# Rebalancing ACT, DVE and PE work in the fused attention and expert kernel: softmax scaling, second-layer decay set-up, weight refill slots, early V projection and tail gate order

A Trainium2 kernel in raw Bass, reviewed for correctness before it was run.

## The reference

~~~python
import numpy as np
import jax
import jax.numpy as jnp
def _softmax(x, axis=-1):
    return jax.nn.softmax(x, axis=axis)
def _gelu(x):
    return jax.nn.gelu(x, approximate=True)
def _silu(x):
    return jax.nn.silu(x)
def _sigmoid(x):
    return jax.nn.sigmoid(x)
def _layernorm(x, axis=-1, eps=1e-05):
    m = jnp.mean(x, axis=axis, keepdims=True)
    v = jnp.var(x, axis=axis, keepdims=True)
    return (x - m) / jnp.sqrt(v + eps)
def _scatter_add(tgt, idx, src, axis=0):
    return tgt.at[idx].add(src)
def _segment_sum(src, seg, n):
    return jax.ops.segment_sum(src, seg, n)
kernel_name = 'mk_adaln_attn_ffn_d1_seqx_r8_47e517'
def setup_inputs(seed: int=0):
    np.random.seed(seed)
    _w = jnp.asarray
    def _rec_inputs():
        import jax
        import jax.numpy as jnp
        _rk = jax.random.key(seed)
        x = -0.000125 + 0.9999 * jax.random.normal(jax.random.fold_in(_rk, 1), (4, 256, 256), jnp.float32)
        _lenS = 256 - jax.random.randint(jax.random.fold_in(_rk, 7), (4,), 0, max(1, 256 // 4) + 1, jnp.int32)
        _lenS2 = 256 - jax.random.randint(jax.random.fold_in(_rk, 8), (4,), 0, max(1, 256 // 4) + 1, jnp.int32)
        fside_BxSxS_0 = -1.52775e-05 + 0.999936 * jax.random.normal(jax.random.fold_in(_rk, 11), (4, 256, 256), jnp.float32)
        cond_512 = -5.03954e-05 + 1.00559 * jax.random.normal(jax.random.fold_in(_rk, 12), (4, 64), jnp.float32)
        return (x, fside_BxSxS_0, cond_512)
    x, fside_BxSxS_0, cond_512 = _rec_inputs()
    def _L0_cond_setup():
        import jax, jax.numpy as jnp
        from jax import lax
        import numpy as np
        B, T, C, TD = (8, 256, 256, 64)
        def _bi_wkv(r, k, v, w, u, time_emb):
            tf = jax.nn.sigmoid(jnp.sum(time_emb, axis=-1))[:, None, None]
            decay = jnp.exp(-jnp.exp(w.astype(jnp.float32)))[None, :] * (0.5 + 0.5 * tf[:, :, 0])
            kf = k.astype(jnp.float32)
            vf = v.astype(jnp.float32)
            ek = jnp.exp(jnp.minimum(kf, 30.0))
            ekv = ek * vf
            def step(carry, x):
                a, b = carry
                ekv_t, ek_t = x
                a = a * decay + ekv_t
                b = b * decay + ek_t
                return ((a, b), (a, b))
            ekv_t = jnp.swapaxes(ekv, 0, 1)
            ek_t = jnp.swapaxes(ek, 0, 1)
            init = (jnp.zeros_like(decay), jnp.zeros_like(decay))
            _, (nf, df) = lax.scan(step, init, (ekv_t, ek_t))
            _, (nb, db) = lax.scan(step, init, (ekv_t, ek_t), reverse=True)
            nf = jnp.swapaxes(nf, 0, 1)
            df = jnp.swapaxes(df, 0, 1)
            nb = jnp.swapaxes(nb, 0, 1)
            db = jnp.swapaxes(db, 0, 1)
            euk = jnp.exp(jnp.minimum(u.astype(jnp.float32)[None, None, :] + kf, 30.0))
            num = nf + nb - ekv + euk * vf
            den = df + db - ek + euk
            base = jax.nn.sigmoid(r.astype(jnp.float32)) * (num / jnp.maximum(den, 1e-08))
            out = base * (0.8 + 0.2 * tf)
            return out.astype(r.dtype)
        key = jax.random.key(seed)
        ks = jax.random.split(key, 6)
        return {'r': jax.random.normal(ks[0], (B, T, C), dtype=jnp.float32), 'k': jax.random.normal(ks[1], (B, T, C), dtype=jnp.float32), 'v': jax.random.normal(ks[2], (B, T, C), dtype=jnp.float32), 'w': jax.random.normal(ks[3], (C,), dtype=jnp.float32), 'u': jax.random.normal(ks[4], (C,), dtype=jnp.float32), 'time_emb': jax.random.normal(ks[5], (B, TD), dtype=jnp.float32)}
    _L0_cond_all = _L0_cond_setup()
    _L0_cond_in = {k: v for k, v in _L0_cond_all.items() if k in ('w', 'u')}
    del _L0_cond_all
    def _L0_attn_setup():
        import jax, jax.numpy as jnp
        import numpy as np
        key = jax.random.key(seed)
        ks = jax.random.split(key, 5)
        B, S, D = (1, 512, 256)
        H, Dh = (16, 128)
        scale = 1.0 / np.sqrt(D).astype(np.float32)
        return {'x': jax.random.normal(ks[0], (B, S, D), dtype=jnp.float32), 'W_K': jax.random.normal(ks[1], (H, Dh, D), dtype=jnp.float32) * scale, 'W_Q': jax.random.normal(ks[2], (H, Dh, D), dtype=jnp.float32) * scale, 'W_V': jax.random.normal(ks[3], (H, Dh, D), dtype=jnp.float32) * scale, 'W_O': jax.random.normal(ks[4], (D, H * Dh), dtype=jnp.float32) * scale}
    _L0_attn_all = _L0_attn_setup()
    _L0_attn_in = {k: v for k, v in _L0_attn_all.items() if k in ('W_K', 'W_Q', 'W_V', 'W_O')}
    del _L0_attn_all
    def _L0_cond2_setup():
        import jax, jax.numpy as jnp
        from jax import lax
        import numpy as np
        B, T, C, TD = (8, 256, 256, 64)
        def _bi_wkv(r, k, v, w, u, time_emb):
            tf = jax.nn.sigmoid(jnp.sum(time_emb, axis=-1))[:, None, None]
            decay = jnp.exp(-jnp.exp(w.astype(jnp.float32)))[None, :] * (0.5 + 0.5 * tf[:, :, 0])
            kf = k.astype(jnp.float32)
            vf = v.astype(jnp.float32)
            ek = jnp.exp(jnp.minimum(kf, 30.0))
            ekv = ek * vf
            def step(carry, x):
                a, b = carry
                ekv_t, ek_t = x
                a = a * decay + ekv_t
                b = b * decay + ek_t
                return ((a, b), (a, b))
            ekv_t = jnp.swapaxes(ekv, 0, 1)
            ek_t = jnp.swapaxes(ek, 0, 1)
            init = (jnp.zeros_like(decay), jnp.zeros_like(decay))
            _, (nf, df) = lax.scan(step, init, (ekv_t, ek_t))
            _, (nb, db) = lax.scan(step, init, (ekv_t, ek_t), reverse=True)
            nf = jnp.swapaxes(nf, 0, 1)
            df = jnp.swapaxes(df, 0, 1)
            nb = jnp.swapaxes(nb, 0, 1)
            db = jnp.swapaxes(db, 0, 1)
            euk = jnp.exp(jnp.minimum(u.astype(jnp.float32)[None, None, :] + kf, 30.0))
            num = nf + nb - ekv + euk * vf
            den = df + db - ek + euk
            base = jax.nn.sigmoid(r.astype(jnp.float32)) * (num / jnp.maximum(den, 1e-08))
            out = base * (0.8 + 0.2 * tf)
            return out.astype(r.dtype)
        key = jax.random.key(seed)
        ks = jax.random.split(key, 6)
        return {'r': jax.random.normal(ks[0], (B, T, C), dtype=jnp.float32), 'k': jax.random.normal(ks[1], (B, T, C), dtype=jnp.float32), 'v': jax.random.normal(ks[2], (B, T, C), dtype=jnp.float32), 'w': jax.random.normal(ks[3], (C,), dtype=jnp.float32), 'u': jax.random.normal(ks[4], (C,), dtype=jnp.float32), 'time_emb': jax.random.normal(ks[5], (B, TD), dtype=jnp.float32)}
    _L0_cond2_all = _L0_cond2_setup()
    _L0_cond2_in = {k: v for k, v in _L0_cond2_all.items() if k in ('w', 'u')}
    del _L0_cond2_all
    def _L0_ffn_setup():
        import jax, jax.numpy as jnp
        import numpy as np
        B, S, D, E, TOPK = (4, 256, 256, 8, 2)
        key = jax.random.key(seed)
        k1, k2, k3 = jax.random.split(key, 3)
        x = jax.random.normal(k1, (B, S, D), dtype=jnp.float32)
        gate_w = jax.random.normal(k2, (E, D), dtype=jnp.float32) * 0.02
        expert_w = jax.random.normal(k3, (E, D, D), dtype=jnp.float32) / np.sqrt(D)
        expert_b = jnp.zeros((E, D), dtype=jnp.float32)
        return {'x': x, 'gate_w': gate_w, 'expert_w': expert_w, 'expert_b': expert_b}
    _L0_ffn_all = _L0_ffn_setup()
    _L0_ffn_in = {k: v for k, v in _L0_ffn_all.items() if k in ('gate_w', 'expert_w', 'expert_b')}
    del _L0_ffn_all
    return {'x': x, 'fside_BxSxS_0': fside_BxSxS_0, 'cond_512': cond_512, 'L0_cond_w': _L0_cond_in['w'], 'L0_cond_u': _L0_cond_in['u'], 'L0_attn_W_K': _L0_attn_in['W_K'], 'L0_attn_W_Q': _L0_attn_in['W_Q'], 'L0_attn_W_V': _L0_attn_in['W_V'], 'L0_attn_W_O': _L0_attn_in['W_O'], 'L0_cond2_w': _L0_cond2_in['w'], 'L0_cond2_u': _L0_cond2_in['u'], 'L0_ffn_gate_w': _L0_ffn_in['gate_w'], 'L0_ffn_expert_w': _L0_ffn_in['expert_w'], 'L0_ffn_expert_b': _L0_ffn_in['expert_b']}
def reference(x, fside_BxSxS_0, cond_512, L0_cond_w, L0_cond_u, L0_attn_W_K, L0_attn_W_Q, L0_attn_W_V, L0_attn_W_O, L0_cond2_w, L0_cond2_u, L0_ffn_gate_w, L0_ffn_expert_w, L0_ffn_expert_b):
    import jax
    import jax.numpy as jnp
    def _L0_cond_ref(r, k, v, w, u, time_emb):
        import jax, jax.numpy as jnp
        from jax import lax
        import numpy as np
        B, T, C, TD = (8, 256, 256, 64)
        def _bi_wkv(r, k, v, w, u, time_emb):
            tf = jax.nn.sigmoid(jnp.sum(time_emb, axis=-1))[:, None, None]
            decay = jnp.exp(-jnp.exp(w.astype(jnp.float32)))[None, :] * (0.5 + 0.5 * tf[:, :, 0])
            kf = k.astype(jnp.float32)
            vf = v.astype(jnp.float32)
            ek = jnp.exp(jnp.minimum(kf, 30.0))
            ekv = ek * vf
            def step(carry, x):
                a, b = carry
                ekv_t, ek_t = x
                a = a * decay + ekv_t
                b = b * decay + ek_t
                return ((a, b), (a, b))
            ekv_t = jnp.swapaxes(ekv, 0, 1)
            ek_t = jnp.swapaxes(ek, 0, 1)
            init = (jnp.zeros_like(decay), jnp.zeros_like(decay))
            _, (nf, df) = lax.scan(step, init, (ekv_t, ek_t))
            _, (nb, db) = lax.scan(step, init, (ekv_t, ek_t), reverse=True)
            nf = jnp.swapaxes(nf, 0, 1)
            df = jnp.swapaxes(df, 0, 1)
            nb = jnp.swapaxes(nb, 0, 1)
            db = jnp.swapaxes(db, 0, 1)
            euk = jnp.exp(jnp.minimum(u.astype(jnp.float32)[None, None, :] + kf, 30.0))
            num = nf + nb - ekv + euk * vf
            den = df + db - ek + euk
            base = jax.nn.sigmoid(r.astype(jnp.float32)) * (num / jnp.maximum(den, 1e-08))
            out = base * (0.8 + 0.2 * tf)
            return out.astype(r.dtype)
        return _bi_wkv(r, k, v, w, u, time_emb)
    def _L0_attn_ref(x, W_K, W_Q, W_V, W_O):
        import jax, jax.numpy as jnp
        import numpy as np
        b, pos, d_model = x.shape
        d_head = W_K.shape[1]
        k = jnp.einsum('ihd,bpd->biph', W_K, x)
        q = jnp.einsum('ihd,bpd->biph', W_Q, x)
        v = jnp.einsum('ihd,bpd->biph', W_V, x)
        scores = jnp.einsum('biph,biqh->biqp', k, q)
        mask = jnp.tril(jnp.ones((pos, pos), dtype=x.dtype))
        masked = scores * mask - jnp.float32(10000000000.0) * (1.0 - mask)
        attn = jax.nn.softmax(masked / jnp.sqrt(jnp.float32(d_head)), axis=-1)
        z = jnp.einsum('biqp,biph->biqh', attn, v)
        z_flat = jnp.transpose(z, (0, 2, 1, 3)).reshape(b, pos, -1)
        out = jnp.einsum('df,bqf->bqd', W_O, z_flat)
        return out
    def _L0_cond2_ref(r, k, v, w, u, time_emb):
        import jax, jax.numpy as jnp
        from jax import lax
        import numpy as np
        B, T, C, TD = (8, 256, 256, 64)
        def _bi_wkv(r, k, v, w, u, time_emb):
            tf = jax.nn.sigmoid(jnp.sum(time_emb, axis=-1))[:, None, None]
            decay = jnp.exp(-jnp.exp(w.astype(jnp.float32)))[None, :] * (0.5 + 0.5 * tf[:, :, 0])
            kf = k.astype(jnp.float32)
            vf = v.astype(jnp.float32)
            ek = jnp.exp(jnp.minimum(kf, 30.0))
            ekv = ek * vf
            def step(carry, x):
                a, b = carry
                ekv_t, ek_t = x
                a = a * decay + ekv_t
                b = b * decay + ek_t
                return ((a, b), (a, b))
            ekv_t = jnp.swapaxes(ekv, 0, 1)
            ek_t = jnp.swapaxes(ek, 0, 1)
            init = (jnp.zeros_like(decay), jnp.zeros_like(decay))
            _, (nf, df) = lax.scan(step, init, (ekv_t, ek_t))
            _, (nb, db) = lax.scan(step, init, (ekv_t, ek_t), reverse=True)
            nf = jnp.swapaxes(nf, 0, 1)
            df = jnp.swapaxes(df, 0, 1)
            nb = jnp.swapaxes(nb, 0, 1)
            db = jnp.swapaxes(db, 0, 1)
            euk = jnp.exp(jnp.minimum(u.astype(jnp.float32)[None, None, :] + kf, 30.0))
            num = nf + nb - ekv + euk * vf
            den = df + db - ek + euk
            base = jax.nn.sigmoid(r.astype(jnp.float32)) * (num / jnp.maximum(den, 1e-08))
            out = base * (0.8 + 0.2 * tf)
            return out.astype(r.dtype)
        return _bi_wkv(r, k, v, w, u, time_emb)
    def _L0_ffn_ref(x, gate_w, expert_w, expert_b):
        import jax, jax.numpy as jnp
        import numpy as np
        B, S, D, E, TOPK = (4, 256, 256, 8, 2)
        batch_shape = x.shape[:-1]
        xf = x.reshape(-1, x.shape[-1])
        T = xf.shape[0]
        logits = jnp.einsum('td,ed->te', xf, gate_w)
        top_w, top_i = jax.lax.top_k(logits, TOPK)
        top_w = jax.nn.softmax(top_w.astype(jnp.float32), axis=-1).astype(x.dtype)
        gates = jnp.zeros((T, logits.shape[-1]), dtype=x.dtype)
        gates = gates.at[jnp.arange(T)[:, None], top_i].set(top_w)
        y = jnp.einsum('td,edo->eto', xf, expert_w) + expert_b[:, None, :]
        out = jnp.einsum('te,eto->to', gates, y)
        return out.reshape(*batch_shape, -1)
    x = x + _L0_attn_ref(_L0_cond_ref(x, fside_BxSxS_0, fside_BxSxS_0, L0_cond_w, L0_cond_u, cond_512), L0_attn_W_K, L0_attn_W_Q, L0_attn_W_V, L0_attn_W_O)
    x = x + _L0_ffn_ref(_L0_cond2_ref(x, fside_BxSxS_0, fside_BxSxS_0, L0_cond2_w, L0_cond2_u, cond_512), L0_ffn_gate_w, L0_ffn_expert_w, L0_ffn_expert_b)
    return x
_drawn_inputs = setup_inputs
def setup_inputs(seed=0):
    import zlib
    import numpy as np
    out = dict(_drawn_inputs(seed))
    spreads = {'L0_ffn_expert_b': (0.0, 0.1)}
    factors = {}
    for name, (base, spread) in spreads.items():
        noise = np.random.default_rng([zlib.crc32(name.encode()), seed]).standard_normal(out[name].shape)
        drawn = base * np.exp(spread * noise) if base else spread * noise
        out[name] = jnp.asarray(drawn.astype(out[name].dtype))
    for name, factor in factors.items():
        out[name] = (out[name] * factor).astype(out[name].dtype)
    return out
~~~

## The kernel before

This version passed the check below.

Parts that the change does not touch are left out, as marked.

~~~python
import concourse.bass as bass
import concourse.mybir as mybir
from concourse.alu_op_type import AluOpType as ALU
ACT = mybir.ActivationFunctionType
AX = mybir.AxisListType
F32, F32R, U32 = mybir.dt.float32, mybir.dt.float32r, mybir.dt.uint32
P = 128
B, T, C = 4, 256, 256
TD = 64
H, DH = 16, 128
E = 8
CB = C // P
N = B * T
GROUPS, GH = 4, 4
TT = T // P
SLOT_Q, SLOT_K, SLOT_V, SLOT_O = range(4)
EXPERT_SLOTS = (SLOT_V, SLOT_Q, SLOT_K, SLOT_O)
SCALE = float(DH) ** -0.5
MASKED = -1e10
HUGE = 3.0e38
LIMIT = 30.0
EXP_LIMIT = 10686474581524.463
BLOCKS = [(g, b) for b in range(B) for g in (0, 1)] + [(g, b) for g in (2, 3) for b in range(B)]
UNITS = GH * len(BLOCKS)
LAST_BLOCK = [max(i for i, (g, _) in enumerate(BLOCKS) if g == group) for group in range(GROUPS)]
CONDS = [(b, w) for w in (0, 1) for b in range(B)]
COND_START = (None, None, 5, 13, 21, 29, 37, 45)
COND_DVE, COND_ACT, COND_POOL = (13, 13), (9, 7), (5, 5)
DVE_PLACES = {"min": (-3, "E"), "xd": (0, "M"), "xn": (1, "M"), "gd": (2, "M"), "gn": (3, "M"), "den": (4, "M"),
              "r0": (5, "M"), "r1": (6, "M"), "y": (7, "M")}
ACT_PLACES = {"exps": (-2, "E"), "sxd": (0, "E"), "sxn": (1, "E"), "e1": (2, "E"), "yhi": (7, "E")}
POOL_PLACES = {"ekv": -1, "clamp": 2, "den": 3, "eukv": 4, "num": 5, "y_low": 8}
DVE_FIRST = {"xd": (0, "M"), "xn": (0, "E"), "gd": (1, "M"), "gn": (1, "E"), "den": (2, "M"), "r0": (2, "E"), "r1": (3, "M"), "y": (4, "M")}
ACT_FIRST = {"sxd": (0, "E"), "sxn": (1, "M"), "e1": (1, "E"), "yhi": (4, "E")}
POOL_FIRST = {"ekv": 0, "clamp": 1, "den": 2, "eukv": 3, "num": 4, "y_low": 5}
REFILL = {1: (("qk", 0, -1), ("qk", 1, 0), ("v", 0, 1), ("qk", 2, 2), ("v", 1, 2), ("qk", 3, 3), ("o", 0, 5), ("o", 1, 8)),
          2: (("qk", 0, 25), ("qk", 1, 26), ("v", 0, 26), ("qk", 2, 27), ("v", 1, 27), ("qk", 3, 29), ("o", 0, 32), ("o", 1, 33)),
          3: (("qk", 0, 34), ("qk", 1, 35), ("qk", 2, 37), ("qk", 3, 40), ("v", 0, 41), ("v", 1, 42), ("o", 0, 43), ("o", 1, 45)),
          4: (("v", 0, 48), ("v", 1, 49), ("qk", 0, 50), ("qk", 1, 51), ("qk", 2, 52), ("qk", 3, 53), ("o", 0, 54), ("o", 1, 55))}
SHARES_ACT = (2, 3)
GATE_STEPS = 14
LOGITS_AT = {57: 0, 61: 1}
GATES_AT = {58: 0, 63: 1}
WARM = 5
def cond_base(n, per_kind):
    return sum(per_kind[CONDS[m][1]] for m in range(2 - n % 2, n, 2))
def build(nc, ctx, ap):
    def sb(name, shape, dt):
        return ctx.enter_context(nc.sbuf_tensor(name, shape, dt))
    def sem(name):
        return ctx.enter_context(nc.semaphore(name))
    xT = sb("xT", [P, B, CB, T], F32)
    fT = sb("fT", [P, B, CB, T], F32)
    wu = sb("wu", [P, 4, CB], F32)
    temb = sb("temb", [TD, B], F32)
    ones = sb("ones", [TD, P], F32)
    gate_w = sb("gate_w", [P, CB, E], F32)
    expert_b = sb("expert_b", [E, C], F32)
# ... lines 59 to 61 left out
    tf = sb("tf", [P, B], F32)
    tdec = sb("tdec", [P, B], F32)
    tout = sb("tout", [P, B], F32)
    thalf = sb("thalf", [P, B], F32)
    ew = sb("ew", [P, 2, CB], F32)
    decay = sb("decay", [P, 2, CB, B], F32)
    rest = sb("rest", [P, 2, CB, B], F32)
    tiles = sb("tiles", [P, 2, 7, CB, T], F32)
# ... lines 70 to 100 left out
    def ps(name):
        return ctx.enter_context(nc.psum_tensor(name, [P, 512], F32))
# ... lines 103 to 116 left out
    consts, const_step, ones_set, tsummed = sem("consts"), sem("const_step"), sem("ones_set"), sem("tsummed")
    pre_dve, pre_act = sem("pre_dve"), sem("pre_act")
    f_dve, f_act = sem("f_dve"), sem("f_act")
    c_dve, c_act, c_pool = ([sem(f"c_{n}{k}") for k in range(2)] for n in ("dve", "act", "pool"))
# ... lines 121 to 135 left out
    EK, EUK, EKV, XD, XN, GD, GN = range(7)
# ... lines 137 to 144 left out
    f_e1 = t0[:, XD]
    def w_view(t, kind, part):
        if kind == "qk":
            return t[:, SLOT_Q:SLOT_K + 1, :, part * DH:(part + 1) * DH]
        return t[:, SLOT_V if kind == "v" else SLOT_O, part]
    PARTS = {"qk": GH, "v": 2, "o": 2}
# ... lines 151 to 197 left out
    def _(pool):
# ... lines 199 to 202 left out
        pool.affine_select(out=identf[:], in_=identf[:], compare_op=ALU.not_equal, fill=1.0, base=0,
                           pattern=[[-1, P]], channel_multiplier=1).then_inc(consts, 1)
        pool.affine_select(out=negmask[:, 1], in_=negmask[:, 1], compare_op=ALU.is_ge, fill=MASKED, base=0,
                           pattern=[[-1, P]], channel_multiplier=1).then_inc(consts, 1)
        pool.memset(pT[:, :, :, 0:P].bitcast(F32), 0.0).then_inc(consts, 1)
        for e in range(E):
            pool.memset(iota[:, e:e + 1], float(e)).then_inc(consts, 1)
        def refill(kind, g, part):
            hi, lo = {"v": (whi_v, wlo_v), "qk": (whi_qk, wlo_qk), "o": (whi_o, wlo_o)}[kind]
            pool.wait_ge(hi, g * PARTS[kind] + part + 1)
            pool.tensor_tensor(w_view(w_lo[:, g % 2], kind, part), w_view(raw, kind, part),
                               w_view(w_hi[:, g % 2], kind, part).bitcast(F32), ALU.subtract).then_inc(lo, 1)
        def products(n):
            b, w = CONDS[n]
            k, d0, a0, p0 = n % 2, cond_base(n, COND_DVE), cond_base(n, COND_ACT), cond_base(n, COND_POOL)
            t, f = tiles[:, n % 2], cols(fT, b)
            def ekv():
                pool.wait_ge(c_act[k], a0 + 1)
                pool.tensor_tensor(t[:, EKV], t[:, EK], f, ALU.mult).then_inc(c_pool[k], 1)
            def clamp():
                pool.wait_ge(c_act[k], a0 + 3)
                pool.tensor_scalar(t[:, EUK], t[:, EUK], EXP_LIMIT, None, ALU.min).then_inc(c_pool[k], 1)
            def den():
                pool.wait_ge(c_dve[k], d0 + 7)
                pool.wait_ge(c_pool[k], p0 + 2)
                pool.tensor_tensor(t[:, XD], t[:, EUK], t[:, GD], ALU.add).then_inc(c_pool[k], 1)
            def eukv():
                pool.wait_ge(c_dve[k], d0 + 5)
                pool.tensor_tensor(t[:, EKV], t[:, EUK], f, ALU.mult).then_inc(c_pool[k], 1)
            def num():
                pool.wait_ge(c_dve[k], d0 + 9)
# ... lines 234 to 236 left out
        def shares(u):
            k = u % 2
            pool.wait_ge(recipd, u + 1)
            pool.tensor_scalar(prob[:, k, 0:P], prob[:, k, 0:P], rsum[:, k, 0:1], None, ALU.mult)
            pool.tensor_scalar(prob[:, k, P:3 * P], prob[:, k, P:3 * P], rsum[:, k, 1:2], None, ALU.mult).then_inc(shared, 1)
        def y_low(n):
            b, k = CONDS[n][0], n % 2
# ... lines 244 to 248 left out
        work = {}
        def at(u, f, *args):
            work.setdefault(u, []).append((f, args))
        for n in range(1, len(CONDS)):
            pieces = products(n)
            for name, u in (POOL_FIRST if n == 1 else POOL_PLACES).items():
                if name != "y_low" or CONDS[n][1] == 0:
                    at(u if n == 1 else COND_START[n] + u, pieces[name])
        for g, places in REFILL.items():
            for kind, part, u in places:
                at(u + 1, refill, kind, g, part)
        at(58, y2_low, 0)
        at(62, y2_low, 1)
        for h in range(GH):
            refill("qk", 0, h)
        for kind in ("v", "o"):
            for part in range(2):
                refill(kind, 0, part)
        for u in range(UNITS):
            for f, args in work.get(u, ()):
                f(*args)
            if u not in SHARES_ACT:
                shares(u)
        y2_low(2)
        y2_low(3)
    @block.scalar
    def _(act):
        def refill(kind, g, part):
            landed, hi = {"v": (raw_v, whi_v), "qk": (raw_qk, whi_qk), "o": (raw_o, whi_o)}[kind]
            act.wait_ge(landed, g * 16 + 16)
            if g > 1:
                freed, per_block = {"v": (v_done, TT), "qk": (qk_done, GH), "o": (o_done, CB)}[kind]
                act.wait_ge(freed, per_block * (LAST_BLOCK[g - 2] + 1))
            act.activation(w_view(w_hi[:, g % 2], kind, part), w_view(raw, kind, part), ACT.Copy).then_inc(hi, 1)
        def scaled(x, w, c, b):
            return act.activation(x[:, 0:T - 1], x[:, 0:T - 1], ACT.Copy, scale=rest[:, w, c, b:b + 1])
        act.dma_start(temb[:], ap["temb"]).then_inc(in_temb, 16)
        act.dma_start(wu[:], ap["wu"]).then_inc(in_wu, 16)
        act.wait_ge(in_wu, 16)
        act.activation(ew[:], wu[:, 0:4:2], ACT.Exp).then_inc(pre_act, 1)
        act.wait_ge(pre_act, 1)
        act.activation(ew[:], ew[:], ACT.Exp, scale=-1.0).then_inc(pre_act, 1)
        act.wait_ge(tsummed, 1)
        act.activation(tf[:], ts, ACT.Exp, scale=-1.0).then_inc(pre_act, 1)
        act.wait_ge(f_dve, 1)
        act.activation(f_ek, t0[:, EK], ACT.Exp).then_inc(f_act, 1)
        for c in range(CB):
            act.activation(f_euk[:, c], fT[:, 0, c], ACT.Exp, bias=wu[:, 1, c:c + 1]).then_inc(f_act, 1)
        act.wait_ge(pre_dve, 2)
        act.activation(tout[:], tf[:], ACT.Copy, scale=0.2, bias=0.8).then_inc(pre_act, 1)
        act.activation(thalf[:], tf[:], ACT.Copy, scale=0.1, bias=0.4).then_inc(pre_act, 1)
        act.wait_ge(pre_dve, 7)
        for c in range(CB):
            act.wait_ge(f_dve, 2 + c)
            scaled(f_xd[c], 0, c, 0).then_inc(f_act, 1)
        for c in range(CB):
            act.wait_ge(f_dve, 5 + c)
            scaled(f_xn[c], 0, c, 0).then_inc(f_act, 1)
        refill("qk", 0, 0)
        refill("qk", 0, 1)
        act.wait_ge(in_x0, 16)
        act.activation(f_e1, cols(xT, 0), ACT.Exp, scale=-1.0).then_inc(f_act, 1)
        act.wait_ge(f_act, 8)
        act.activation(f_e1, f_e1, ACT.Copy, bias=1.0).then_inc(f_act, 1)
        refill("qk", 0, 2)
        refill("qk", 0, 3)
        for part in range(2):
            refill("v", 0, part)
        def cond(n):
            b, w = CONDS[n]
            k, d0, a0, p0 = n % 2, cond_base(n, COND_DVE), cond_base(n, COND_ACT), cond_base(n, COND_POOL)
            t = tiles[:, k]
            def exps():
                act.wait_ge(c_dve[k], d0 + 1)
                act.activation(t[:, EK], t[:, EK], ACT.Exp).then_inc(c_act[k], 1)
                for c in range(CB):
                    act.activation(t[:, EUK, c], fT[:, b, c], ACT.Exp,
                                   bias=wu[:, 2 * w + 1, c:c + 1]).then_inc(c_act[k], 1)
            def sxd():
                for c in range(CB):
                    act.wait_ge(c_dve[k], d0 + 2 + c)
                    scaled(t[:, XD, c], w, c, b).then_inc(c_act[k], 1)
            def sxn():
                for c in range(CB):
                    act.wait_ge(c_dve[k], d0 + 4 + c)
                    scaled(t[:, XN, c], w, c, b).then_inc(c_act[k], 1)
            def e1():
                act.wait_ge(landed_x(b), 16)
                act.wait_ge(c_dve[k], d0 + 3)
                act.wait_ge(c_pool[k], p0 + 1)
                act.activation(t[:, EK], cols(xT, b), ACT.Exp, scale=-1.0).then_inc(c_act[k], 1)
                act.wait_ge(c_act[k], a0 + 8)
                act.activation(t[:, EK], t[:, EK], ACT.Copy, bias=1.0).then_inc(c_act[k], 1)
            def yhi():
                act.wait_ge(c_dve[k], d0 + 13)
                act.activation(cols(y_hi, b), t[:, XN], ACT.Copy).then_inc(yhi_done, 1)
            return {"exps": exps, "sxd": sxd, "sxn": sxn, "e1": e1, "yhi": yhi}
        def tanh(b):
            act.wait_ge(x_added, 13 + b)
            if b < 2:
                act.wait_ge(c_dve[b], cond_base(6 + b, COND_DVE) + COND_DVE[1])
            else:
                act.wait_ge(y2_done, b - 1)
            act.activation(tiles[:, b % 2, EK], cols(xT, b), ACT.Tanh, scale=0.5).then_inc(tanh_done, 1)
        def y2_high(b):
            act.wait_ge(y2_done, b + 1)
            act.activation(cols(y_hi, b), cols(y2, b), ACT.Copy).then_inc(y2hi_done, 1)
        def base_copy(b):
            act.wait_ge(based, b + 1)
            if b == 0:
                act.wait_ge(c_dve[1], cond_base(7, COND_DVE) + COND_DVE[1])
            act.activation(acc[:, b], psB[:].rearrange("p (t n) -> p t n", t=TT),
                           ACT.Copy).then_inc(base_added, 1)
        def gate_exp(b):
            act.wait_ge(gate_step, b * GATE_STEPS + 4)
            act.activation(gexp[:], gap[:], ACT.Exp).then_inc(gate_soft, 1)
        def gates_copy(b):
            act.wait_ge(gT_done, b + 1)
            if b < 2:
                act.wait_ge(pv_done, [u for u in GATES_AT if GATES_AT[u] == b][0] + 1)
            act.activation(gatesT[:, b], psG, ACT.Copy).then_inc(gT_copied, 1)
        def qk_high(u):
            act.wait_ge(qk_done, u + 1)
            if u > 1:
                act.wait_ge(scored, u - 1)
            act.activation(qk_hi[:, u % 2], psQK[u % 2][:], ACT.Copy).then_inc(qk_hi_done, 1)
        def v_high(i, t):
            act.wait_ge(v_done, TT * i + t + 1)
            if i > 1:
                act.wait_ge(pv_done, GH * (i - 1))
            act.activation(v_hi[:, i % 2, t], psV[:], ACT.Copy).then_inc(v_hi_done, 1)
        def exps(u):
            k = u % 2
            for n, (q, lo, hi) in enumerate(((1, P, 3 * P), (0, 0, P))):
                act.wait_ge(maxed, 2 * u + n + 1)
                ins = act.activation(prob[:, k, lo:hi], prob[:, k, lo:hi], ACT.Exp, scale=-1.0,
                                     bias=ntop[:, k, q:q + 1], accum_out=ssum[:, k, q:q + 1])
            ins.then_inc(exped, 1)
        def shares(u):
            k = u % 2
            act.wait_ge(recipd, u + 1)
            act.activation(prob[:, k, 0:P], prob[:, k, 0:P], ACT.Copy, scale=rsum[:, k, 0:1])
            act.activation(prob[:, k, P:3 * P], prob[:, k, P:3 * P], ACT.Copy, scale=rsum[:, k, 1:2]).then_inc(shared, 1)
        def pT_high(u):
            act.wait_ge(turned, u + 1)
            if u > 1:
                act.wait_ge(pv_done, u - 1)
            act.activation(pT[:, u % 2, 0, P:4 * P], psT[:, 0:3 * P], ACT.Copy).then_inc(pT_hi_done, 1)
        def z_high(u):
            i, h = u // GH, u % GH
            if u in GATES_AT:
                gates_copy(GATES_AT[u])
            act.wait_ge(pv_done, u + 1)
            if i > 1:
                act.wait_ge(o_done, CB * (i - 1))
            act.activation(z_hi[:, i % 2, h], psZ[:, 0:T], ACT.Copy).then_inc(z_hi_done, 1)
        work = {}
        def at(u, place, f, *args):
            work.setdefault((u, place), []).append((f, args))
        for n in range(1, len(CONDS)):
            pieces = cond(n)
            for name, (u, place) in (ACT_FIRST if n == 1 else ACT_PLACES).items():
                if name not in ("e1", "yhi") or CONDS[n][1] == 0:
                    at(u if n == 1 else COND_START[n] + u, place, pieces[name])
        for g, places in REFILL.items():
            for kind, part, u in places:
                at(u, "M" if u % GH < TT and g > 1 else "E", refill, kind, g, part)
        at(56, "E", tanh, 0)
        at(57, "E", y2_high, 0)
        at(59, "M", gate_exp, 0)
        at(60, "E", tanh, 1)
        at(61, "E", y2_high, 1)
        at(63, "M", gate_exp, 1)
        at(62, "E", base_copy, 0)
        def do(u, place):
            for f, args in work.get((u, place), ()):
                f(*args)
        def first_y_high(c):
            act.wait_ge(f_dve, 18 + 4 * c)
            act.activation(y_hi[:, 0, c], f_xn[c], ACT.Copy).then_inc(f_act, 1)
        first_y_high(0)
        for part in range(2):
            refill("o", 0, part)
        first_y_high(1)
        qk_high(0)
        qk_high(1)
        cond(1)["exps"]()
        v_high(0, 0)
        act.wait_ge(pre_dve, 11)
        do(-1, "E")
        for u in range(UNITS):
            i, h = u // GH, u % GH
            exps(u)
            if h < TT and u:
                v_high(i, h)
            do(u, "M")
            if u + 2 < UNITS:
                qk_high(u + 2)
            if 2 <= u:
                z_high(u - 2)
            if u in SHARES_ACT:
                shares(u)
            if 1 <= u:
                pT_high(u - 1)
            do(u, "E")
        z_high(UNITS - 2)
        pT_high(UNITS - 1)
        tanh(2)
        z_high(UNITS - 1)
        y2_high(2)
        tanh(3)
        base_copy(1)
        gate_exp(2)
        y2_high(3)
        gate_exp(3)
        for b in (2, 3):
            gates_copy(b)
            base_copy(b)
    @block.vector
    def _(dve):
        dve.wait_ge(in_f0, 16)
        dve.tensor_scalar(t0[:, EK], cols(fT, 0), LIMIT, None, ALU.min).then_inc(f_dve, 1)
        dve.wait_ge(pre_act, 3)
        dve.tensor_scalar(tf[:], tf[:], 1.0, None, ALU.add).then_inc(pre_dve, 1)
        dve.wait_ge(pre_dve, 1)
        dve.reciprocal(tf[:], tf[:]).then_inc(pre_dve, 1)
        dve.wait_ge(pre_dve, 2)
        dve.tensor_scalar(tdec[:], tf[:], 0.5, 0.5, ALU.mult, ALU.add).then_inc(pre_dve, 1)
        dve.wait_ge(pre_dve, 3)
        for c in range(CB):
            dve.tensor_scalar(decay[:, 0, c], tdec[:], ew[:, 0, c:c + 1], None, ALU.mult).then_inc(pre_dve, 1)
        def dec(w, c, b):
            return decay[:, w, c, b:b + 1].to_broadcast([P, T])
        def forward(out, x, w, c, b):
            return dve.tensor_tensor_scan(out, dec(w, c, b), x, 0.0, ALU.mult, ALU.add)
        def backward(out, x, w, c, b):
            return dve.tensor_tensor_scan(out[:, ::-1], dec(w, c, b), x[:, ::-1], 0.0, ALU.mult, ALU.add)
        dve.wait_ge(pre_dve, 5)
        dve.wait_ge(f_act, 1)
        for c in range(CB):
            forward(f_xd[c], f_ek[:, c], 0, c, 0).then_inc(f_dve, 1)
        dve.tensor_tensor(f_ekv, f_ek, cols(fT, 0), ALU.mult).then_inc(f_dve, 1)
        def rests(w):
            dve.tensor_scalar(rest[:, w], decay[:, w], -1.0, 1.0, ALU.mult, ALU.add).then_inc(pre_dve, 1)
            dve.wait_ge(pre_dve, 6 + 4 * w)
            dve.scalar_tensor_tensor(rest[:, w], decay[:, w], 1.0, rest[:, w], ALU.add, ALU.mult).then_inc(pre_dve, 1)
        rests(0)
        dve.wait_ge(f_dve, 4)
        for c in range(CB):
            forward(f_xn[c], f_ekv[:, c], 0, c, 0).then_inc(f_dve, 1)
        for c in range(CB):
            dve.wait_ge(f_act, 4 + c)
            backward(t0[:, GD, c], f_xd[c], 0, c, 0).then_inc(f_dve, 1)
        dve.wait_ge(f_act, 3)
        dve.scalar_tensor_tensor(f_eukv, f_euk, EXP_LIMIT, cols(fT, 0), ALU.min, ALU.mult).then_inc(f_dve, 1)
        for c in range(CB):
            dve.wait_ge(f_act, 6 + c)
            backward(t0[:, GN, c], f_xn[c], 0, c, 0).then_inc(f_dve, 1)
        for c in range(CB):
            dve.wait_ge(f_dve, 7 + c)
            dve.scalar_tensor_tensor(f_xd[c], f_euk[:, c], EXP_LIMIT, t0[:, GD, c], ALU.min, ALU.add).then_inc(f_dve, 1)
        dve.wait_ge(f_act, 9)
        for c in range(CB):
            dve.wait_ge(f_dve, 12 + c)
            dve.scalar_tensor_tensor(f_xd[c], f_xd[c], 1e-8, f_e1[:, c], ALU.max, ALU.mult).then_inc(f_dve, 1)
        def first_y(c):
            dve.tensor_tensor(f_xn[c], f_eukv[:, c], t0[:, GN, c], ALU.add).then_inc(f_dve, 1)
            dve.wait_ge(f_dve, 17 + 4 * c)
            dve.scalar_tensor_tensor(f_xn[c], f_xn[c], tout[:, 0:1], t0[:, GD, c], ALU.mult, ALU.mult).then_inc(f_dve, 1)
        def first_y_low(c):
            dve.wait_ge(f_act, 10 + c)
            dve.tensor_tensor(y_lo[:, 0, c], f_xn[c], y_hi[:, 0, c].bitcast(F32), ALU.subtract).then_inc(f_dve, 1)
        def cond(n):
# ... lines 522 to 524 left out
            def clamp():
# ... lines 526 to 528 left out
                if n > 2:
# ... lines 530 to 532 left out
                    if CONDS[n - 2][1] == 0:
                        dve.wait_ge(yhi_done, CONDS[n - 2][0])
                        dve.wait_ge(ylo_done, CONDS[n - 2][0])
                dve.tensor_scalar(t[:, EK], f, LIMIT, None, ALU.min).then_inc(c_dve[k], 1)
            def xd():
                dve.wait_ge(c_act[k], a0 + 1)
# ... lines 539 to 552 left out
            def den():
                dve.wait_ge(c_pool[k], p0 + 3)
                if w == 0:
                    dve.wait_ge(c_act[k], a0 + 9)
                    dve.scalar_tensor_tensor(t[:, XD], t[:, XD], 1e-8, t[:, EK], ALU.max, ALU.mult).then_inc(c_dve[k], 1)
                else:
                    dve.tensor_scalar(t[:, XD], t[:, XD], 1e-8, None, ALU.max).then_inc(c_dve[k], 1)
            def recip(c):
                dve.wait_ge(c_dve[k], d0 + 10)
                dve.reciprocal(t[:, GD, c], t[:, XD, c]).then_inc(c_dve[k], 1)
            def y():
                dve.wait_ge(c_pool[k], p0 + 5)
                dve.wait_ge(c_dve[k], d0 + 12)
                if w == 0:
                    dve.scalar_tensor_tensor(t[:, XN], t[:, XN], tout[:, b:b + 1], t[:, GD], ALU.mult, ALU.mult).then_inc(c_dve[k], 1)
                else:
                    dve.scalar_tensor_tensor(cols(num2, b), t[:, XN], thalf[:, b:b + 1], t[:, GD], ALU.mult, ALU.mult).then_inc(c_dve[k], 1)
            return {"min": clamp, "xd": xd, "xn": xn, "gd": gd, "gn": gn, "den": den,
                    "r0": lambda: recip(0), "r1": lambda: recip(1), "y": y}
        def y2_last(b):
            n = 4 + b
            dve.wait_ge(c_dve[n % 2], cond_base(n, COND_DVE) + COND_DVE[1])
            dve.wait_ge(tanh_done, b + 1)
            dve.scalar_tensor_tensor(cols(y2, b), tiles[:, b % 2, EK], 1.0, cols(num2, b), ALU.add, ALU.mult).then_inc(y2_done, 1)
        def maxima(u):
            k = u % 2
# ... lines 579 to 590 left out
        def qk_low(u):
            dve.wait_ge(qk_hi_done, u + 1)
            dve.tensor_tensor(qk_lo[:, u % 2], psQK[u % 2][:], qk_hi[:, u % 2].bitcast(F32), ALU.subtract).then_inc(qk_ready, 1)
        def v_low(i, t):
            dve.wait_ge(v_hi_done, TT * i + t + 1)
            dve.tensor_tensor(v_lo[:, i % 2, t], psV[:], v_hi[:, i % 2, t].bitcast(F32), ALU.subtract).then_inc(v_ready, 1)
# ... lines 597 to 625 left out
        def gate_last(b):
            n = b * GATE_STEPS
            dve.wait_ge(gate_soft, b + 1)
            dve.tensor_scalar(gden[:], gexp[:], 1.0, None, ALU.add).then_inc(gate_step, 1)
            dve.wait_ge(gate_step, n + 8)
            dve.reciprocal(gw1[:], gden[:]).then_inc(gate_step, 1)
            dve.wait_ge(gate_step, n + 9)
            dve.tensor_tensor(gw2[:], gexp[:], gw1[:], ALU.mult).then_inc(gate_step, 1)
            dve.wait_ge(gate_step, n + 10)
            for t in range(TT):
                dve.tensor_scalar(gates[:, b, t], iota[:], bestf[:, t, 0:1], gw1[:, t:t + 1], ALU.is_equal, ALU.mult).then_inc(gate_step, 1)
                dve.tensor_scalar(gsec[:, t], iota[:], bestf[:, t, 1:2], gw2[:, t:t + 1], ALU.is_equal, ALU.mult).then_inc(gate_step, 1)
            dve.wait_ge(gate_step, n + GATE_STEPS)
            dve.tensor_tensor(gates[:, b], gates[:, b], gsec[:], ALU.add).then_inc(gates_done, 1)
        def add_experts(j):
# ... lines 641 to 644 left out
            if slot:
                dve.wait_ge(expert_read, j - TT + 1)
            else:
                dve.wait_ge(base_added, b + 1)
            for e in range(2):
                part, g = (psB[:, 0:C] if e and j == 8 * B - 1 else psE[j % 4][:, e * C:(e + 1) * C]), gates[:, b, t, 2 * slot + e:2 * slot + e + 1]
                if e:
                    dve.wait_ge(expert_half, j + 1)
                if e and j == 8 * B - 1:
                    dve.wait_ge(last_half, 1)
                dve.scalar_tensor_tensor(a, part, g, a, ALU.mult, ALU.add).then_inc(expert_read if e else expert_half, 1)
        work = {}
        def at(u, place, f, *args):
            work.setdefault((u, place), []).append((f, args))
        for n in range(1, len(CONDS)):
            pieces = cond(n)
            for name, (u, place) in (DVE_FIRST if n == 1 else DVE_PLACES).items():
                at(u if n == 1 else COND_START[n] + u, place, pieces[name])
        for i in range(len(BLOCKS) - 2):
            at(GH * (i + 2), "M", add_output, i)
        at(57, "M", y2_last, 0)
        at(58, "E", gate_first, 0)
        at(59, "E", gate_last, 0)
        at(61, "M", y2_last, 1)
        at(62, "E", gate_first, 1)
        at(63, "E", gate_last, 1)
        at(63, "E", add_experts, 0)
        def do(u, place):
            for f, args in work.get((u, place), ()):
                f(*args)
        dve.wait_ge(pre_act, 5)
        dve.wait_ge(f_dve, 14)
        dve.reciprocal(t0[:, GD, 0], f_xd[0]).then_inc(f_dve, 1)
        first_y(0)
        dve.wait_ge(f_dve, 15)
        dve.reciprocal(t0[:, GD, 1], f_xd[1]).then_inc(f_dve, 1)
        first_y_low(0)
        first_y(1)
        cond(1)["min"]()
        for c in range(CB):
            dve.tensor_scalar(decay[:, 1, c], tdec[:], ew[:, 1, c:c + 1], None, ALU.mult).then_inc(pre_dve, 1)
        first_y_low(1)
        dve.wait_ge(pre_dve, 9)
        rests(1)
        dve.wait_ge(consts, 3 + E)
        qk_low(0)
        qk_low(1)
        for u in range(UNITS):
            maxima(u)
            do(u, "M")
            reciprocals(u)
            i, h = u // GH, u % GH
            if h < TT:
                v_low(i, h)
            if u + 2 < UNITS:
                qk_low(u + 2)
            if 2 <= u:
                z_low(u - 2)
            if 1 <= u:
                pT_low(u - 1)
            do(u, "E")
        add_output(14)
        add_experts(1)
        z_low(UNITS - 2)
        pT_low(UNITS - 1)
        add_experts(2)
        z_low(UNITS - 1)
        y2_last(2)
        add_experts(3)
        add_output(15)
        add_experts(4)
# ... lines 716 to 728 left out
    def _(pe):
        def three(out, pairs, first=True, last=True):
            n = len(pairs)
            for k, ((ah, al), (bh, bl)) in enumerate(pairs):
                pe.matmul(out, ah, bh, start=first and k == 0, stop=False)
                pe.matmul(out, ah, bl, start=False, stop=False)
                ins = pe.matmul(out, al, bh, start=False, stop=last and k == n - 1)
            return ins
        def both(hi, lo, *index):
            return hi[index], lo[index]
        ALL = slice(None)
        def y_waits(b):
            if b == 0:
                pe.wait_ge(f_dve, 23)
            else:
                pe.wait_ge(ylo_done, b)
        def project_qk_half(u, c):
# ... lines 746 to 759 left out
        def project_v_half(i, t, c):
            g, b = BLOCKS[i]
            return three(psV[:], [(both(y_hi, y_lo, ALL, b, c, slice(t * P, (t + 1) * P)),
                                   both(w_hi, w_lo, ALL, g % 2, SLOT_V, c))], c == 0, c == CB - 1)
        def project_v(i, t):
            g, b = BLOCKS[i]
            pe.wait_ge(wlo_v, 2 * (g + 1))
# ... lines 767 to 771 left out
        def scores(u):
            k = u % 2
            pe.wait_ge(qk_ready, u + 1)
            if u > 1:
                pe.wait_ge(maxed, 2 * (u - 1))
            for q, part in enumerate((qk_hi, qk_lo)):
                pe.matmul(psS[k][:, 0:T], part[:, k, 0:P], qk[:, k, :, T:T + P], start=q == 0, stop=q == 1)
            three(psS[k][:, T:2 * T], [(both(qk_hi, qk_lo, ALL, k, slice(P, T)),
                                        both(qk_hi, qk_lo, ALL, k, slice(T, 2 * T)))]).then_inc(scored, 1)
        def turn(u):
# ... lines 782 to 786 left out
            if u in LOGITS_AT:
                logits(LOGITS_AT[u])
            for n, c in enumerate((2, 0, 1)):
                ins = pe.transpose(psT[:, n * P:(n + 1) * P], prob[:, u % 2, c * P:(c + 1) * P], identf[:])
            ins.then_inc(turned, 1)
        def values(u):
# ... lines 793 to 797 left out
            if u in GATES_AT:
                gates_turn(GATES_AT[u])
            three(psZ[:, 0:T],
                  [(both(v_hi, v_lo, ALL, i % 2, kb, slice(h * DH, (h + 1) * DH)),
                    (pT[:, k, 0, (1 - kb) * T:(2 - kb) * T], pT[:, k, 1, (1 - kb) * T:(2 - kb) * T]))
                   for kb in range(TT)]).then_inc(pv_done, 1)
        def output(i, c):
# ... lines 805 to 810 left out
            three(psO[:, c * T:(c + 1) * T], [(both(o_hi, o_lo, ALL, h, slice(c * P, (c + 1) * P)),
                                               both(z_hi, z_lo, ALL, i % 2, h)) for h in range(GH)]).then_inc(o_done, 1)
        def logits(b):
            if b == 0:
                pe.wait_ge(in_late, 32)
# ... lines 816 to 823 left out
            ins.then_inc(logits_done, 1)
        def gates_turn(b):
            pe.wait_ge(gates_done, b + 1)
            if b == 2:
# ... lines 828 to 832 left out
            ins.then_inc(gT_done, 1)
        def base(b):
            if b:
                pe.wait_ge(base_added, b)
            else:
                pe.wait_ge(v_ready, TT * len(BLOCKS))
            pe.wait_ge(x_added, 13 + b)
            pe.wait_ge(gT_copied, b + 1)
            for t in range(TT):
                for c in range(CB):
                    pe.matmul(psB[:, t * C + c * P:t * C + (c + 1) * P], xT[:, b, c, t * P:(t + 1) * P], identf[:],
                              start=t == 0 and c == 0, stop=False, is_transpose=True)
            for t in range(TT):
                ins = pe.matmul(psB[:, t * C:(t + 1) * C], gatesT[:, b, t * P:(t + 1) * P], expert_b[:],
                                start=False, stop=t == TT - 1)
            ins.then_inc(based, 1)
        def expert_waits(j):
            if j > 3:
                pe.wait_ge(expert_read, j - 3)
            elif j < 2:
                pe.wait_ge(qk_ready, UNITS - 1 + j)
            else:
                pe.wait_ge(maxed, 2 * (UNITS - 3 + j))
            if j == 0:
# ... lines 857 to 875 left out
        pe.wait_ge(consts, 3 + E)
        pe.wait_ge(f_dve, 7)
        for n in range(WARM):
            for c in range(CB):
                pe.matmul(psQK[0][:, c * T:(c + 1) * T], identf[:], fT[:, 0, c], start=True, stop=True)
        pe.wait_ge(wlo_qk, 2)
        pe.wait_ge(f_dve, 20)
        project_qk_half(0, 0)
        project_qk_half(1, 0)
        pe.wait_ge(wlo_v, 2)
        project_v_half(0, 0, 0)
        y_waits(0)
        project_qk_half(0, 1).then_inc(qk_done, 1)
        project_qk_half(1, 1).then_inc(qk_done, 1)
        project_v_half(0, 0, 1).then_inc(v_done, 1)
        for u in range(UNITS):
            i, h = u // GH, u % GH
            scores(u)
            if h < TT and u:
                project_v(i, h)
            if u == UNITS - 2:
                experts(0)
            if u + 2 < UNITS:
                project_qk(u + 2)
            if u > 1:
                values(u - 2)
            if u:
                turn(u - 1)
            if u == UNITS - 2:
                experts(1)
            if u == UNITS - 1:
                experts(2)
            if h >= TT and i:
                output(i - 1, h - TT)
            if u == UNITS - 2:
                base(0)
        experts(3)
        values(UNITS - 2)
        turn(UNITS - 1)
        experts(4)
        values(UNITS - 1)
        experts(5)
        for c in range(CB):
            output(len(BLOCKS) - 1, c)
        base(1)
        experts(6)
        logits(2)
        late = {8: [(logits, 3)], 9: [(gates_turn, 2)], 10: [(base, 2)], 12: [(gates_turn, 3)], 13: [(base, 3)]}
        for j in range(7, 8 * B - 1):
            experts(j)
            for f, b in late.get(j, ()):
                f(b)
        experts_by_halves(8 * B - 1)
    return None
def lay_out(inputs):
    import numpy as np
    def channels_first(a):
        return np.ascontiguousarray(a.reshape(B, T, CB, P).transpose(3, 0, 2, 1))
    def by_channel(a):
        return a.reshape(a.shape[0], CB, P).transpose(2, 1, 0)
    weights = np.empty((GROUPS + 1, P, 4, CB, GH * DH), np.float32)
    for slot, name in ((SLOT_Q, "L0_attn_W_Q"), (SLOT_K, "L0_attn_W_K"), (SLOT_V, "L0_attn_W_V")):
        w = inputs[name]
        for g in range(GROUPS):
            weights[g, :, slot] = by_channel(w[g * GH:(g + 1) * GH].reshape(GH * DH, C))
    wo = inputs["L0_attn_W_O"].reshape(C, GROUPS, GH, DH).transpose(1, 3, 2, 0)
# ... lines 942 to 955 left out
def kernel(**inputs):
# ... lines 957 to 962 left out
    aps = {n: nc.dram_tensor("in_" + n, a.shape, F32, kind="ExternalInput").ap() for n, a in arrays.items()}
    aps["out"] = nc.dram_tensor("out", (N, C), F32, kind="ExternalOutput").ap()
# ... lines 965 to 969 left out
~~~

## The change

The change shortens the start of the unit loop and smooths its tail. ScalarE takes over the softmax scaling of unit 1 and the second layer's decay product. The matching `rest` computation on VectorE moves to unit 10, so nothing early waits for it. Weight refills all go to the end of a unit's ACT slot, the second V projection goes behind the Q/K projection of unit 3, and the late gate and base steps are spread further apart among the expert matmuls.

~~~diff
--- before.py
+++ after.py
@@ -36,9 +36,9 @@
 REFILL = {1: (("qk", 0, -1), ("qk", 1, 0), ("v", 0, 1), ("qk", 2, 2), ("v", 1, 2), ("qk", 3, 3), ("o", 0, 5), ("o", 1, 8)),
           2: (("qk", 0, 25), ("qk", 1, 26), ("v", 0, 26), ("qk", 2, 27), ("v", 1, 27), ("qk", 3, 29), ("o", 0, 32), ("o", 1, 33)),
           3: (("qk", 0, 34), ("qk", 1, 35), ("qk", 2, 37), ("qk", 3, 40), ("v", 0, 41), ("v", 1, 42), ("o", 0, 43), ("o", 1, 45)),
           4: (("v", 0, 48), ("v", 1, 49), ("qk", 0, 50), ("qk", 1, 51), ("qk", 2, 52), ("qk", 3, 53), ("o", 0, 54), ("o", 1, 55))}
-SHARES_ACT = (2, 3)
+SHARES_ACT = (1, 2, 3)
 GATE_STEPS = 14
 LOGITS_AT = {57: 0, 61: 1}
 GATES_AT = {58: 0, 63: 1}
 WARM = 5
@@ -296,8 +296,11 @@
             act.activation(f_euk[:, c], fT[:, 0, c], ACT.Exp, bias=wu[:, 1, c:c + 1]).then_inc(f_act, 1)
         act.wait_ge(pre_dve, 2)
         act.activation(tout[:], tf[:], ACT.Copy, scale=0.2, bias=0.8).then_inc(pre_act, 1)
         act.activation(thalf[:], tf[:], ACT.Copy, scale=0.1, bias=0.4).then_inc(pre_act, 1)
+        act.wait_ge(pre_dve, 3)
+        for c in range(CB):
+            act.activation(decay[:, 1, c], tdec[:], ACT.Copy, scale=ew[:, 1, c:c + 1]).then_inc(pre_act, 1)
         act.wait_ge(pre_dve, 7)
         for c in range(CB):
             act.wait_ge(f_dve, 2 + c)
             scaled(f_xd[c], 0, c, 0).then_inc(f_act, 1)
@@ -324,8 +327,10 @@
                 for c in range(CB):
                     act.activation(t[:, EUK, c], fT[:, b, c], ACT.Exp,
                                    bias=wu[:, 2 * w + 1, c:c + 1]).then_inc(c_act[k], 1)
             def sxd():
+                if n == 4:
+                    act.wait_ge(pre_dve, 9)
                 for c in range(CB):
                     act.wait_ge(c_dve[k], d0 + 2 + c)
                     scaled(t[:, XD, c], w, c, b).then_inc(c_act[k], 1)
             def sxn():
@@ -411,9 +416,9 @@
                 if name not in ("e1", "yhi") or CONDS[n][1] == 0:
                     at(u if n == 1 else COND_START[n] + u, place, pieces[name])
         for g, places in REFILL.items():
             for kind, part, u in places:
-                at(u, "M" if u % GH < TT and g > 1 else "E", refill, kind, g, part)
+                at(u, "E", refill, kind, g, part)
         at(56, "E", tanh, 0)
         at(57, "E", y2_high, 0)
         at(59, "M", gate_exp, 0)
         at(60, "E", tanh, 1)
@@ -433,9 +438,8 @@
         qk_high(0)
         qk_high(1)
         cond(1)["exps"]()
         v_high(0, 0)
-        act.wait_ge(pre_dve, 11)
         do(-1, "E")
         for u in range(UNITS):
             i, h = u // GH, u % GH
             exps(u)
@@ -459,12 +463,13 @@
         tanh(3)
         base_copy(1)
         gate_exp(2)
         y2_high(3)
+        gates_copy(2)
+        base_copy(2)
         gate_exp(3)
-        for b in (2, 3):
-            gates_copy(b)
-            base_copy(b)
+        gates_copy(3)
+        base_copy(3)
     @block.vector
     def _(dve):
         dve.wait_ge(in_f0, 16)
         dve.tensor_scalar(t0[:, EK], cols(fT, 0), LIMIT, None, ALU.min).then_inc(f_dve, 1)
@@ -489,9 +494,9 @@
             forward(f_xd[c], f_ek[:, c], 0, c, 0).then_inc(f_dve, 1)
         dve.tensor_tensor(f_ekv, f_ek, cols(fT, 0), ALU.mult).then_inc(f_dve, 1)
         def rests(w):
             dve.tensor_scalar(rest[:, w], decay[:, w], -1.0, 1.0, ALU.mult, ALU.add).then_inc(pre_dve, 1)
-            dve.wait_ge(pre_dve, 6 + 4 * w)
+            dve.wait_ge(pre_dve, 6 + 2 * w)
             dve.scalar_tensor_tensor(rest[:, w], decay[:, w], 1.0, rest[:, w], ALU.add, ALU.mult).then_inc(pre_dve, 1)
         rests(0)
         dve.wait_ge(f_dve, 4)
         for c in range(CB):
@@ -659,8 +664,12 @@
         for n in range(1, len(CONDS)):
             pieces = cond(n)
             for name, (u, place) in (DVE_FIRST if n == 1 else DVE_PLACES).items():
                 at(u if n == 1 else COND_START[n] + u, place, pieces[name])
+        def late_rests():
+            dve.wait_ge(pre_act, 7)
+            rests(1)
+        at(10, "M", late_rests)
         for i in range(len(BLOCKS) - 2):
             at(GH * (i + 2), "M", add_output, i)
         at(57, "M", y2_last, 0)
         at(58, "E", gate_first, 0)
@@ -680,22 +689,20 @@
         dve.reciprocal(t0[:, GD, 1], f_xd[1]).then_inc(f_dve, 1)
         first_y_low(0)
         first_y(1)
         cond(1)["min"]()
-        for c in range(CB):
-            dve.tensor_scalar(decay[:, 1, c], tdec[:], ew[:, 1, c:c + 1], None, ALU.mult).then_inc(pre_dve, 1)
         first_y_low(1)
-        dve.wait_ge(pre_dve, 9)
-        rests(1)
         dve.wait_ge(consts, 3 + E)
         qk_low(0)
         qk_low(1)
         for u in range(UNITS):
             maxima(u)
+            if u == 0:
+                v_low(0, 0)
             do(u, "M")
             reciprocals(u)
             i, h = u // GH, u % GH
-            if h < TT:
+            if h < TT and u:
                 v_low(i, h)
             if u + 2 < UNITS:
                 qk_low(u + 2)
             if 2 <= u:
@@ -890,14 +897,16 @@
         project_v_half(0, 0, 1).then_inc(v_done, 1)
         for u in range(UNITS):
             i, h = u // GH, u % GH
             scores(u)
-            if h < TT and u:
+            if h < TT and u > 1:
                 project_v(i, h)
             if u == UNITS - 2:
                 experts(0)
             if u + 2 < UNITS:
                 project_qk(u + 2)
+            if u == 1:
+                project_v(0, 1)
             if u > 1:
                 values(u - 2)
             if u:
                 turn(u - 1)
@@ -919,9 +928,9 @@
             output(len(BLOCKS) - 1, c)
         base(1)
         experts(6)
         logits(2)
-        late = {8: [(logits, 3)], 9: [(gates_turn, 2)], 10: [(base, 2)], 12: [(gates_turn, 3)], 13: [(base, 3)]}
+        late = {8: [(logits, 3)], 10: [(gates_turn, 2)], 12: [(base, 2)], 14: [(gates_turn, 3)], 16: [(base, 3)]}
         for j in range(7, 8 * B - 1):
             experts(j)
             for f, b in late.get(j, ()):
                 f(b)
~~~

## The check

The check is the build for the chip, then a run in the instruction-level simulator with its race detector on. The run must end, and the outputs must be finite and agree with the reference within bounds. The ways it can end:

A. it passes
B. a data race: two accesses to the same memory (SBUF, PSUM or DRAM) that nothing orders, a PSUM bank conflict among them
C. a semaphore race: a wait that different increments can meet, or an increment or clear that is not ordered with a wait and can change what the wait sees
D. deadlock or hang: instructions wait on each other for ever, whether the build finds the cycle, the simulator stops, or the run times out
E. NaN or inf turns up in an output or on the way
F. wrong values: finite, but they differ from the reference by more than the check allows
G. a read of memory that was never written or still holds another tile's data, or an access out of bounds
H. the build refuses the kernel: no space, an operand or instruction that the hardware rules do not allow, or a check of the builder such as low-precision accumulation
I. the chip stops the program with an error

## The review, before the run

**`shared`: the doubtful place.** This semaphore has two producers. Pool runs `shares(u)` unless `u in SHARES_ACT`; ACT runs the rest. Both end in `.then_inc(shared, 1)`, so a count names a unit only if the increments are ordered across engines.

Old tuple (2, 3):
- Pool 1 before ACT 2: ACT waits `recipd` 3. DVE reaches `reciprocals(2)` only after `den` at (2,"M"), which waits `c_pool` p0+3. Pool issues that `den` at u = 2, after `shares(1)`. Ordered.
- ACT 3 before Pool 4: `recipd` 5 needs `exps(4)`, which follows `shares(3)` on ACT. Ordered.

New tuple (1, 2, 3) needs Pool 0 before ACT 1:
- ACT waits `recipd` 2. Before `reciprocals(1)`, DVE runs `maxima(0)`, `v_low(0, 0)`, `xd`, `reciprocals(0)`, `qk_low(2)`, `xn`, `maxima(1)` and `gd`.
- The only Pool result waited for in that list is `ekv` (p0+1), consumed by `xn`. Pool issues it before `shares(0)`.
- ACT's own path is `exps(1)`, `v_high(0, 1)`, `sxn`, `qk_high(3)`, `shares(1)`. On PE, `project_qk(3)` and `project_v(0, 1)` both precede `turn(0)`. ACT's wait on `turned`, in `pT_high(0)`, comes after `shares(1)`.
- Pool must finish `ekv` and the group-1 `refill("qk", 1, 0)` before `shares(0)`, so it may run late.

No visible line orders the two increments. The wait before `turn(0)`, presumably `shared >= 1`, can be met by ACT's unit 1 while Pool is still scaling `prob[:, 0]`. Even if Pool wins in time, the count is ambiguous. The hidden parts of `maxima`, `reciprocals` and `turn` would have to supply the edge.

**Decay and rest: safe.** `pre_act` runs 1–5 as before, then 6 and 7 for `decay[:, 1]`. ACT reads `ew` after `pre_dve` 3, which follows DVE's wait on `pre_act` 3, so ACT's own `ew` write is covered. `pre_dve` is 7 after `rests(0)`; `rests(1)` gives 8 and 9, and `6 + 2 * w` waits for 8. DVE waits `pre_act` 7 at unit 10, before condition 4 starts at 21. ACT waits `pre_dve` 9 in `sxd` of n == 4. Condition 1 has w = 0, so removing the wait for 11 does not expose `rest[:, 1]`.

**V projection: safe.** `v_low(0, 0)` runs once, before `do(0, "M")`; `h < TT and u` skips the second call. PE issues `project_v(0, 1)` once. ACT's `v_high(0, 1)` itself waits only for `v_done` from PE, and no cycle is visible.

**Refills: safe.** Moving M to E delays only the ACT copy within the same unit. Group 2 Q/K part 0 is at unit 25 and is first used by `project_qk(32)` at PE step 30. The `freed` counts are met no later than before.

**Tail: mostly closed.** `gate_exp(3)` now follows `base_copy(2)`, so it follows `base(2)` after `experts(12)`, which waits `expert_read` 9. DVE's `gate_last(3)` must therefore come after `add_experts(8)` and before `add_experts(15)`. Those DVE lines are hidden; the position is plausible but unproved. `base(3)` after `experts(16)` is in time for `add_experts(24)`.

**Numerics, shapes and builder rules.** Copy with a per-partition `scale` is already used by `scaled`, and the shapes are [P, B]. No new buffers or banks appear.

Least trust: `shared` at units 0 and 1.

A 0.20, B 0.08, C 0.56, D 0.11, E 0.01, F 0.02, G 0.01, H 0.01, I 0.00

Forecast: C

## The result

The version failed with a semaphore race.

~~~text
SemaphoreRace: Activation (I-580) increments semaphore 145:shared from 1 to 2 and is not ordered after PE (I-3365)'s wait for it >= 1, which can be met by Pool (I-148) (incremented it to 1) and also by this update: on hardware the wait may pass after either.
~~~

## The repair

A later version passed the same check. Against the failing version:

~~~diff
--- before.py
+++ after.py
@@ -31,19 +31,19 @@
 ACT_PLACES = {"exps": (-2, "E"), "sxd": (0, "E"), "sxn": (1, "E"), "e1": (2, "E"), "yhi": (7, "E")}
 POOL_PLACES = {"ekv": -1, "clamp": 2, "den": 3, "eukv": 4, "num": 5, "y_low": 8}
 DVE_FIRST = {"xd": (0, "M"), "xn": (0, "E"), "gd": (1, "M"), "gn": (1, "E"), "den": (2, "M"), "r0": (2, "E"), "r1": (3, "M"), "y": (4, "M")}
 ACT_FIRST = {"sxd": (0, "E"), "sxn": (1, "M"), "e1": (1, "E"), "yhi": (4, "E")}
 POOL_FIRST = {"ekv": 0, "clamp": 1, "den": 2, "eukv": 3, "num": 4, "y_low": 5}
 REFILL = {1: (("qk", 0, -1), ("qk", 1, 0), ("v", 0, 1), ("qk", 2, 2), ("v", 1, 2), ("qk", 3, 3), ("o", 0, 5), ("o", 1, 8)),
           2: (("qk", 0, 25), ("qk", 1, 26), ("v", 0, 26), ("qk", 2, 27), ("v", 1, 27), ("qk", 3, 29), ("o", 0, 32), ("o", 1, 33)),
           3: (("qk", 0, 34), ("qk", 1, 35), ("qk", 2, 37), ("qk", 3, 40), ("v", 0, 41), ("v", 1, 42), ("o", 0, 43), ("o", 1, 45)),
           4: (("v", 0, 48), ("v", 1, 49), ("qk", 0, 50), ("qk", 1, 51), ("qk", 2, 52), ("qk", 3, 53), ("o", 0, 54), ("o", 1, 55))}
-SHARES_ACT = (1, 2, 3)
+SHARES_ACT = (0, 1, 2, 3)
 GATE_STEPS = 14
 LOGITS_AT = {57: 0, 61: 1}
 GATES_AT = {58: 0, 63: 1}
 WARM = 5
 def cond_base(n, per_kind):
     return sum(per_kind[CONDS[m][1]] for m in range(2 - n % 2, n, 2))
 def build(nc, ctx, ap):
     def sb(name, shape, dt):
         return ctx.enter_context(nc.sbuf_tensor(name, shape, dt))
~~~

## Why

**The fault.** The cause is `SHARES_ACT = (1, 2, 3)`. Two engines increment `shared`: Pool runs `shares(u)` under `if u not in SHARES_ACT:`, and ACT runs it under `if u in SHARES_ACT:`. Both bodies end in `.then_inc(shared, 1)`. A count therefore names a unit only where the handover from one engine to the other is ordered.

With the new tuple, Pool's first increment is unit 0 and ACT's first is unit 1. The message shows Pool taking `shared` to 1 and Activation taking it from 1 to 2. Pool does not touch `shared` again until unit 4, so these two increments are units 0 and 1. The PE wait for >= 1 stands in lines left out. The message confirms that it exists, and `turn(0)`, which transposes `prob[:, 0]`, is its natural place.

**What ACT needs for unit 1.**
- ACT reaches `shares(1)` after `exps(1)`, `v_high(0, 1)`, `sxn` and `qk_high(3)`, and then waits `recipd` 2.
- On DVE, the pieces placed before `reciprocals(1)` are `xd`, `xn` and `gd`. The Pool result they should need is `ekv`, the input of the `xn` scan, which Pool issues before `shares(0)`.
- On PE, `project_qk(3)` and `project_v(0, 1)` both stand before `turn(0)`. ACT's wait on `turned`, in `pT_high(0)`, comes after `shares(1)`.

No path leads from Pool's `shares(0)`, or from PE's wait, to ACT's `shares(1)`. The wait for 1 can be met by either increment. In the simulated run Pool came first, but the checker reports the missing order, not the outcome.

**Why the earlier tuple passed.** With `(2, 3)` the first handover was from Pool's unit 1 to ACT's unit 2. DVE runs the `den` of condition 1 at (2, "M"), before `reciprocals(2)`. That `den` has `dve.wait_ge(c_pool[k], p0 + 3)` with p0 = 0. Pool's third increment is its own `den`, issued at u = 2 after `shares(1)`. This edge ordered the increments as a side effect of the placement tables. Moving the handover one unit earlier stepped in front of it.

**The repair.** One line changes: `SHARES_ACT = (0, 1, 2, 3)`. ACT now makes the first four increments from one queue in program order, so counts 1 to 4 name units 0 to 3. The early handover no longer exists.

The remaining one, from ACT's unit 3 to Pool's unit 4, is the one the passing version already had. Pool waits `recipd` 5, and the reciprocals of unit 4 need the sums from `exps(4)`, which ACT issues after `shares(3)`. This is a cure and does not merely silence the check.

**Not related.** The decay product on ACT, `late_rests`, the refill slots, the moved `project_v(0, 1)`, the early `v_low(0, 0)` and the tail order all stay in the repaired version, which passes.

**Not settled.** The bodies of `maxima` and `reciprocals`, most of the bodies of `xd`, `xn` and `gd`, and the start of `turn` are left out, so the absence of an edge there rests on the message. Nothing shows how often ACT would overtake Pool. Keeping `(2, 3)` with the rest of the change should also pass (not run).

## On a chip

It can do harm: if ACT finishes unit 1 before Pool has scaled unit 0, PE may transpose `prob[:, 0]` unscaled or half scaled, and the output would be wrong with no error. This rests on the code and on the Trainium skill's page "Trainium Architecture — The Big Picture", which says that the engines run in parallel and synchronise only through semaphores. Whether the timing on a chip would ever let ACT overtake is not shown.

## The review in hindsight

The review was right in both letter and place. The deciding step was to treat `shared` as a semaphore with two producers and to look for an ordering edge at each handover, under the old tuple and under the new one.

It found the edge that saved the old tuple: DVE's `den` at unit 2 waiting for a Pool result issued after `shares(1)`. It then inferred, with the body of `xn` left out, that the only Pool result waited for in its list of DVE work before `reciprocals(1)` is "`ekv` (p0+1), consumed by `xn`. Pool issues it before `shares(0)`."

It also ruled out an edge through PE by noting that ACT's wait on `turned` comes after `shares(1)`. That closes the other way in which the tool could have accepted the increment, namely as ordered after PE's wait. It said openly that the wait in `turn` was presumed, and the message confirms a PE wait for >= 1. The places it called safe or mostly closed are unchanged in the repaired version that passes. No real flaw stands out.

## What to carry to other kernels

When work that increments a shared semaphore moves from one engine to another, list who makes each increment in count order and find an ordering edge at every change of producer. Such an edge may exist only by accident of placement, so a handover one trip earlier can lose it although the code of both producers is unchanged. Keeping a run of counts on compute instructions of one engine removes the handovers inside that run (DMAs on one queue give no such completion order), and every handover left must still be checked.
